# A change to a kernel

A Trainium2 kernel in raw Bass. Each change is traced through the code before it is run; then its result is given, and at the end why.

## The inputs

From the reference program:

~~~python
kernel_name = 'mk_conv_preact_d2_conv_nchw256_r2_909901'
_drawn_inputs = setup_inputs
def setup_inputs(seed: int=0):
    np.random.seed(seed)
    _w = jnp.asarray
    def _rec_inputs():
        import jax
        import jax.numpy as jnp
        _gk = jax.random.key(seed)
        x = -0.000125 + 0.9999 * jax.random.normal(jax.random.fold_in(_gk, 1), (2, 128, 128, 128), jnp.float32)
        return x
    x = _rec_inputs()
    def _L0_conv_setup():
        import jax, jax.numpy as jnp
        import numpy as np
        DIM = 128
        NUM_HEADS = 16
        WS = 8
        key = jax.random.key(seed)
        ks = jax.random.split(key, 6)
        B, C, H, W = (2, DIM, 128, 128)
        std = 1.0 / np.sqrt(C)
        x = jax.random.normal(ks[0], (B, C, H, W), dtype=jnp.float32)
        ac_w = jax.random.normal(ks[1], (C,), dtype=jnp.float32) * std
        ac_b = jax.random.normal(ks[2], (C,), dtype=jnp.float32) * 0.01
        qkv_w = jax.random.normal(ks[3], (3 * C, C), dtype=jnp.float32) * std
        proj_w = jax.random.normal(ks[4], (C, C), dtype=jnp.float32) * std
        proj_b = jax.random.normal(ks[5], (C,), dtype=jnp.float32) * 0.01
        return {'x': x, 'ac_w': ac_w, 'ac_b': ac_b, 'qkv_w': qkv_w, 'proj_w': proj_w, 'proj_b': proj_b}
    _L0_conv_all = _L0_conv_setup()
    _L0_conv_in = {k: v for k, v in _L0_conv_all.items() if k in ('ac_w', 'ac_b', 'qkv_w', 'proj_w', 'proj_b')}
    del _L0_conv_all
    def _L1_conv_setup():
        import jax, jax.numpy as jnp
        import numpy as np
        key = jax.random.key(seed)
        k1, k2, k3 = jax.random.split(key, 3)
        B, C, H, Wd = (16, 128, 56, 56)
        inp = jax.random.normal(k1, (B, C, H, Wd), dtype=jnp.float32)
        W = jax.random.normal(k2, (C, C, 3, 3), dtype=jnp.float32) / np.sqrt(C * 9)
        bias = jax.random.uniform(k3, (C, 1, 1), dtype=jnp.float32)
        return {'inp': inp, 'W': W, 'bias': bias}
    _L1_conv_all = _L1_conv_setup()
    _L1_conv_in = {k: v for k, v in _L1_conv_all.items() if k in ('W', 'bias')}
    del _L1_conv_all
    return {'x': x, 'L0_conv_ac_w': _L0_conv_in['ac_w'], 'L0_conv_ac_b': _L0_conv_in['ac_b'], 'L0_conv_qkv_w': _L0_conv_in['qkv_w'], 'L0_conv_proj_w': _L0_conv_in['proj_w'], 'L0_conv_proj_b': _L0_conv_in['proj_b'], 'L1_conv_W': _L1_conv_in['W'], 'L1_conv_bias': _L1_conv_in['bias']}
def setup_inputs(seed=0):
    import zlib
    import numpy as np
    out = dict(_drawn_inputs(seed))
    spreads = {}
    factors = {'L0_conv_ac_b': 40.345, 'L0_conv_proj_b': 5.661}
    for name, (base, spread) in spreads.items():
        noise = np.random.default_rng([zlib.crc32(name.encode()), seed]).standard_normal(out[name].shape)
        drawn = base * np.exp(spread * noise) if base else spread * noise
        out[name] = jnp.asarray(drawn.astype(out[name].dtype))
    for name, factor in factors.items():
        out[name] = (out[name] * factor).astype(out[name].dtype)
    return out
~~~

## The kernel

This version passes the check below. Parts that the changes do not touch are left out, as marked.

~~~python
from contextlib import ExitStack
import concourse.bass as bass
from concourse import mybir
F32 = mybir.dt.float32
F16 = mybir.dt.float16
ALU = mybir.AluOpType
ACT = mybir.ActivationFunctionType
AX = mybir.AxisListType
P = 128
BATCH = 2
C = 128
SIDE = 128
PIX = SIDE * SIDE
HEADS, HD, WS = 16, 8, 8
WIN = WS * WS
GROUPS, GC = 32, 4
EPS = 1e-5
UW = 8
UT = UW * WIN
UCOL = UW * WS
ACROSS = SIDE // UCOL
UNITS = PIX // UT
HR, HG, HJ = 2, 4, 2
PAIRS = UW // 2
PARTS = 3
ROWS = HJ * HD * PARTS
HROWS = HD * PARTS
HP = HEADS // 2
# ... lines 29 to 36 stand in the diff
CONV_SCALE = 256.0
TINY = 1e-12
CROWS = 8
CUNITS = SIDE // CROWS
HALO = CROWS + 2
# ... lines 42 to 44 left out
ROW_TAPS = 3
MATS = PLANES * ROW_TAPS
LOADS = 8
AHEAD = 4
def build(nc, x, ac_w, ac_b, qkv_w, proj_w, proj_b, conv_w, conv_b, out):
    stackd = nc.dram_tensor("stack_scratch", [BUFS, 2, P, PARTS, UT], F16, kind="Internal").ap()
    ctx = ExitStack()
    with ctx:
# ... lines 53 to 62 stand in the diff
        w_hi = sb("w_hi", [P, 3, P], F16)
        w_lo = sb("w_lo", [P, 3, P], F16)
        pw = sb("pw", [P, P])
        c_hi = sb("c_hi", [P, MATS, P], F16)
        c_lo = sb("c_lo", [P, MATS, P], F16)
        adds = sb("adds", [P, HJ, VC])
# ... lines 69 to 71 left out
        st = sb("st", [P, UNITS, 6])
        sc = sb("sc", [P, 24])
        cf = sb("cf", [P, 12])
# ... lines 75 to 77 left out
        m_pair = sb("m_pair", [PAIRS * HEADS, 2, P], F16)
# ... lines 79 to 81 left out
        aff = part(0, 512)
        gpre = part(512, 512)
        g32 = part(1024, 512)
        qk = part(1536, 1024).bitcast(F16).rearrange("p (s t) -> p s t", s=4)
        probs = part(2560, 2 * 1024).rearrange("p (s t) -> p s t", s=2)
        guess = [part(4608 + HALF * h, HALF) for h in range(2)]
        o_n = part(5120, 512)
# ... lines 89 to 104 left out
        ps = ctx.enter_context(nc.psum_tensor("ps", [P, 8, 512], F32))
        S_B, ST_B, PV_B, GA, GB = 0, 2, 4, 6, 7
        M_B = PV_B + 1
        NORM = 0
        names = {}
        def sem(name, per=1):
            s = ctx.enter_context(nc.semaphore(name))
            names[name] = (s, per)
            return s
        aff_done = sem("aff_done"); gpre_done = sem("gpre_done"); g32_done = sem("g32_done")
        g_hi_done = sem("g_hi_done"); g_lo_done = sem("g_lo_done")
        q_done = sem("q_done"); k_done = sem("k_done"); v_done = sem("v_done")
        q_hi_done = sem("q_hi_done"); q_lo_done = sem("q_lo_done")
# ... lines 118 to 125 stand in the diff
        st_done = sem("st_done", 4); exp_done = sem("exp_done", 4); pv_done = sem("pv_done", 4)
        ln_done = sem("ln_done", 2); guess_done = sem("guess_done", 2)
        scaled_out = sem("scaled_out", 2); near_out = sem("near_out", 2); less_done = sem("less_done", 2); o_done = sem("o_done", 2)
        proj_done = sem("proj_done"); res_done = sem("res_done"); x1_done = sem("x1_done")
        bn_done = sem("bn_done")
        cx_done = sem("cx_done"); even_planes = sem("even_planes", 2); odd_planes = sem("odd_planes", 2)
        x_hi_done = sem("x_hi_done", PLANES); x_lo_done = sem("x_lo_done", PLANES)
        conv_done = sem("conv_done", PLANES); m0_out = sem("m0_out"); m1_out = sem("m1_out"); m2_out = sem("m2_out", 2)
# ... lines 134 to 137 left out
        pool_set = sem("pool_set"); pe_step = sem("pe_step"); act_step = sem("act_step")
# ... lines 139 to 145 left out
        def after(eng, s, unit, k=None):
            name = next(n for n, (h, _) in names.items() if h is s)
            per = names[name][1]
            eng.wait_ge(s, unit * per + (AHEAD * per + (per if k is None else k)))
            if eng is nc.sync:
                settle(eng)
        def settle(eng):
            eng.sem_inc(settled, 1)
        def pixels(u):
# ... lines 155 to 173 stand in the diff
            with eng.Fori(0, (CUNITS - 4) // 2) as t:
                one(t * 2 + 2, 0, False, False)
                one(t * 2 + 3, 1, False, False)
            for t in range(CUNITS - 2, CUNITS):
                one(t, t % 2, False, t == CUNITS - 1)
        def peeled(i, k):
            return isinstance(i, int) and i == k
# ... lines 181 to 186 left out
        def v_heads(e):
            rows = slice(64 * e, 64 * e + 64)
            return ps[rows, GA, :].rearrange("p (a j d) -> p a j d", j=HJ, d=HD)
        def v_columns(e, buf):
            return v_ext[64 * e:64 * e + 64, buf, :, :, :, HD * e:HD * e + HD].rearrange("p w a j d -> p (w a) j d")
        A_SLOPE, A_OFF, A_MEAN, C_SLOPE, C_OFF = 0, 1, 2, 3, 4
        S_QKV, S_CONV, R_QKV, R_CONV, R_EXP, R_RES, R_MINUS = 0, 1, 2, 3, 4, 5, 6
        @block.sync
        def _(sp):
            sp.dma_start(raw_qkv, qkv_w.rearrange("(t d) c -> d t c", t=3)).then_inc(w_in, 16)
            for c in range(2):
                sp.dma_start(raw_proj.rearrange("o (a j c d) -> o a j c d", j=HJ, c=2, d=HD)[:, :, :, c, :],
                             proj_w.rearrange("o (a c j d) -> o a c j d", c=2, j=HJ, d=HD)[:, :, c, :, :]).then_inc(w_in, 16)
            sp.dma_start(raw_conv, conv_w.rearrange("o i h w -> o i (h w)")).then_inc(w_in, 16)
            for i, v in enumerate((ac_w, ac_b, proj_b)):
                sp.dma_start(vecs[:, i:i + 1], v.rearrange("(c a) -> c a", a=1)).then_inc(w_in, 16)
            sp.dma_start(vecs[:, 3:4], conv_b.rearrange("c a b -> c (a b)")).then_inc(w_in, 16)
# ... lines 204 to 258 stand in the diff
                    after(sp, cadd_done, n)
                    after(sp, out_done, n - 1)
                    sp.dma_start(out[b, :, bass.ds(t * CROWS, CROWS), :], c_out[par][:, :, :]).then_inc(out_done, 16)
                def conv_one(t, par, top, bottom):
                    n = t + b * CUNITS
                    def refill(s, event):
                        sp.dma_start(img[:, bass.ds(s * CROWS, CROWS), :],
                                     x[b + 1, :, bass.ds(s * CROWS, CROWS), :]).then_inc(event, 16)
# ... lines 267 to 282 left out
        def _(pool):
# ... lines 284 to 291 left out
            pool.wait_ge(pool_set, 4)
            g.affine_select(out=ident[:, :], in_=ident[:, :], compare_op=ALU.not_equal, fill=1.0,
                            base=0, pattern=[[-1, P]], channel_multiplier=1).then_inc(pool_set, 1)
            pool.wait_ge(pool_set, 5)
            sv = share[:, :].rearrange("p (a c) -> p a c", c=GC)
            g.affine_select(out=sv, in_=sv, compare_op=ALU.is_ge, fill=0.0,
                            base=0, pattern=[[-GC, GROUPS], [0, GC]], channel_multiplier=1).then_inc(pool_set, 1)
            pool.wait_ge(pool_set, 6)
# ... lines 300 to 322 stand in the diff
                        after(pool, near_out, d, h + 1)
                        after(pool, proj_done, d - 1)
                        settle(pool)
                        g.tensor_scalar(near[h], near[h], -2.0, None, ALU.add).then_inc(less_done, 1)
# ... lines 327 to 343 stand in the diff
                iterations(pool, b, one, late=last_unit if b else None)
                def residual(t, n, par, strip=None):
                    after(pool, m3_out, n)
                    after(pool, m2_out, n)
                    x1 = img[:, bass.ds(t * CROWS, CROWS), :] if strip is None else strip[:, :, :]
                    g.tensor_tensor(c_out[par][:, :, :], c_out[par][:, :, :], x1, ALU.add).then_inc(cadd_done, 1)
# ... lines 350 to 379 left out
        def _(act):
# ... lines 381 to 388 left out
            a.copy(w_hi[:, :, :], ps[:, 0, 0:3 * P].rearrange("p (t d) -> p t d", t=3)).then_inc(act_step, 1)
            act.wait_ge(pe_step, 4)
            a.copy(pw[:, :], ps[:, 1, 0:P]).then_inc(act_step, 1)
            for j in range(MATS // 4):
                act.wait_ge(pe_step, 5 + j)
                a.copy(c_hi[:, 4 * j:4 * j + 4, :], ps[:, 2 + j, :].rearrange("p (t d) -> p t d", d=P)).then_inc(act_step, 1)
# ... lines 395 to 401 stand in the diff
                        after(act, pv_done, d, p - 1)
                        a.activation(probs[:, p % 2, :], ps[:, ST_B:ST_B + 2, :].rearrange("p w t -> p (w t)"), ACT.Exp,
                                     scale=ws[:, R_EXP:R_EXP + 1]).then_inc(exp_done, 1)
                    def guesses(d, h):
                        after(act, pv_done, d, 2 * h + 2)
                        after(act, scaled_out, d - 1, h + 1)
                        after(act, near_out, d - 1, h + 1)
# ... lines 409 to 465 stand in the diff
                    after(act, conv_done, n, 2)
                    after(act, out_done, n - 2)
                    a.activation(outputs(c_out[par], 1), ps[:, PLANES * par + 1, :], ACT.Identity,
                                 scale=ws[:, R_CONV:R_CONV + 1], bias=vecs[:, 3:4]).then_inc(m1_out, 1)
                def conv_one(t, par, top, bottom):
# ... lines 471 to 497 left out
        def _(dve):
# ... lines 499 to 563 left out
            for b in range(BATCH):
                gm, r, t0, t1 = norm(2 * b)
                link(v.tensor_tensor(t0, r, vecs[:, 0:1], ALU.mult))
                link(v.tensor_tensor(t1, t0, gm, ALU.mult))
                link(v.tensor_tensor(sc[:, 9:10], vecs[:, 1:2], t1, ALU.subtract))
                link(v.tensor_tensor(cf[:, A_SLOPE:A_SLOPE + 1], t0, r, ALU.mult))
# ... lines 570 to 617 stand in the diff
                        v.scalar_tensor_tensor(out=gpre.rearrange("p (r c) -> p r c", r=WS),
                                               in0=img[:, bass.ds(row, WS), bass.ds(col, UCOL)],
# ... lines 620 to 632 stand in the diff
                link(v.tensor_copy(cf[:, C_SLOPE:C_SLOPE + 1], r))
                link(v.tensor_tensor(t0, gm, r, ALU.mult))
                v.tensor_scalar(cf[:, C_OFF:C_OFF + 1], t0, -1.0, None, ALU.mult).then_inc(coef_ready, 1)
                dve.wait_ge(coef_ready, 2 * b + 2)
# ... lines 637 to 642 left out
                def outputs_of(n, par, steps=(0, 1, 2, 3)):
                    for step in steps:
                        m, to, old, col, event = sums_of[step]
# ... lines 646 to 708 left out
        def _(pe):
# ... lines 710 to 722 left out
            for q in range(MATS):
                i, k = divmod(q, ROW_TAPS)
                src = mixed[:, i - 1, k, :] if i in (1, 2) else raw_conv[:, :, 3 * k + (0 if i == 0 else 2)]
                mm = t_.transpose(ps[:, 2 + q // 4, (q % 4) * P:(q % 4 + 1) * P], src, ident[:, :])
                if q % 4 == 3:
                    mm.then_inc(pe_step, 1)
            def norm_mean(k):
                pe.wait_ge(aggr_done, k + 1)
                t_.matmul(ps[:, NORM, 0:1], share[:, :], sc[:, 0:1], start=True, stop=True).then_inc(gmean_done, 1)
            def norm_variance(k):
                pe.wait_ge(dev_done, k + 1)
                t_.matmul(ps[:, NORM, 1:2], share[:, :], sc[:, 3:4], start=True, stop=True).then_inc(gvar_done, 1)
            def three(o, lhs_hi, lhs_lo, rhs_hi, rhs_lo, first=True, last=True):
                t_.matmul(o, lhs_hi, rhs_hi, start=first, stop=False)
                t_.matmul(o, lhs_lo, rhs_hi, start=False, stop=False)
                return t_.matmul(o, lhs_hi, rhs_lo, start=False, stop=last)
# ... lines 739 to 752 stand in the diff
                            l_hi, l_lo = g_hi[:, mb, tok], g_lo[:, mb, tok]
                            for k, (lhs, rhs) in enumerate(((l_hi, r_hi), (l_lo, r_hi), (l_hi, r_lo))):
                                for e in range(2):
# ... lines 756 to 772 stand in the diff
                        settle(pe)
                        for w in range(2):
                            tok = slice((2 * p + w) * WIN, (2 * p + w + 1) * WIN)
                            for g in range(HG):
                                h, c = g // 2, g % 2
                                for r in range(HR):
# ... lines 779 to 789 stand in the diff
                            after(pe, v_out, d)
# ... lines 791 to 797 stand in the diff
                            at = (p % 2) * P + w * WIN
                            for j in range(HJ):
                                for k, col in strips:
                                    col += 256 * w + WIN * j
                                    t_.matmul(ps[32 * k:32 * k + 32, PV_B + p // 2, at:at + WIN],
                                              v_pair(md, 2 * p + w, k)[:, 2 * HD * j:2 * HD * j + VC], probs[:, p % 2, col:col + WIN],
                                              start=(j == 0), stop=(j == HJ - 1))
                        at = HALF + (p % 2) * P
                        for j in range(HJ):
                            for k, col in strips:
                                both = probs[:, p % 2, :].rearrange("p (x q) -> p x q", q=256)
                                col = col % 256 + WIN * j
                                mm = t_.matmul(ps[32 * k:32 * k + 32, PV_B + p // 2, at:at + P],
# ... lines 811 to 872 stand in the diff
                def conv_one(t, par, top, bottom):
                    n = t + b * CUNITS
                    for i in range(PLANES):
                        bank = PLANES * par + i
                        after(pe, x_lo_done, n, i + 1)
                        after(pe, (m0_out, m1_out, m2_out, m3_out)[i], n - 2)
                        for k in range(ROW_TAPS):
                            q = i * ROW_TAPS + k
                            mm = three(ps[:, bank, :], c_hi[:, q, :], c_lo[:, q, :],
                                       x_hi[:, i, k:k + CROWS, :], x_lo[:, i, k:k + CROWS, :],
                                       first=(k == 0), last=(k == ROW_TAPS - 1))
# ... lines 884 to 908 left out
~~~

## The check

Each version is built for the chip and then run in the instruction-level simulator with its race detector on. The run must end, and the outputs must be finite and agree with the reference within bounds. A version can fail by a data race, a semaphore race, a deadlock, NaN or inf, wrong values, a read of memory that it has not written, or a refusal by the build. The simulator fills memory that was never written with NaN and refuses most reads of bytes that still belong to an earlier tile.

## Change 1, to the kernel above

~~~diff
--- before.py
+++ after.py
@@ -29,8 +29,7 @@
 VC = 4 * HD
 HALF = 256
 BUFS = 3
-TWO = 2
-TURN = 6
+FIRST = 4
 G_MAX = 6.0
 PAIR_MAX = 4096.0
 QKV_SCALE = PAIR_MAX / (G_MAX * C)
@@ -53,10 +52,8 @@
         def sb(name, shape, dt=F32):
             return ctx.enter_context(nc.sbuf_tensor(name, shape, dt))
         img = sb("img", [P, SIDE, SIDE])
-        q_pl = sb("q_pl", [P, TWO, HG, UT], F16)
-        k_bd = sb("k_bd", [P, TWO, HG, HJ, UT], F16)
-        k_pl = sb("k_pl", [P, TWO, HG, UT], F16)
-        q_bd = sb("q_bd", [P, TWO, HG, HJ, UT], F16)
+        k_pl = sb("k_pl", [P, BUFS, HG, UT], F16)
+        q_bd = sb("q_bd", [P, BUFS, HG, HJ, UT], F16)
         v_ext = sb("v_ext", [P, BUFS, UW, HP // HJ, HJ, VC])
         g_hi = sb("g_hi", [P, BUFS, UT], F16)
         g_lo = sb("g_lo", [P, BUFS, UT], F16)
@@ -118,8 +115,7 @@
         k_hi_done = sem("k_hi_done"); k_lo_done = sem("k_lo_done")
         v_out = sem("v_out", 2)
         q_sent = sem("q_sent", 32); k_sent = sem("k_sent", 32)
-        qc_in = sem("qc_in", 32); kc_in = sem("kc_in", 64)
-        qd_in = sem("qd_in", 64); kd_in = sem("kd_in", 32)
+        q_in = sem("q_in", 64); k_in = sem("k_in", 32)
         s_done = sem("s_done", 4); max_done = sem("max_done", 4)
         mt_done = sem("mt_done"); m_hi_done = sem("m_hi_done"); m_lo_done = sem("m_lo_done")
         m_in = sem("m_in", 64)
@@ -155,19 +151,17 @@
             return (u // ACROSS) * WS, (u % ACROSS) * UCOL
         block = ctx.enter_context(nc.Block())
         def iterations(eng, b, one, late=None):
-            def active(i):
-                return {s for s, lead in (("G", 4), ("H", 3), ("B", 2), ("C", 1), ("D", 0), ("E", -1), ("R", -2))
-                        if 0 <= i + lead < UNITS}
-            first, turns = 2, (UNITS - 6) // TURN
-            for i in range(-4, first):
-                if i == -2 and late:
+            def live_at(i):
+                return lambda lead: 0 <= i + lead < UNITS
+            for i in range(-FIRST, FIRST):
+                if i == 1 - FIRST and late:
                     late()
-                one(i, i % TURN, active(i))
-            with eng.Fori(0, turns) as t:
-                for k in range(TURN):
-                    one(t * TURN + (first + k), (first + k) % TURN, active(first))
-            for i in range(first + turns * TURN, UNITS + 2):
-                one(i, i % TURN, active(i))
+                one(i, i % BUFS, live_at(i))
+            with eng.Fori(0, (UNITS - 2 * FIRST) // BUFS) as t:
+                for k in range(BUFS):
+                    one(t * BUFS + (FIRST + k), (FIRST + k) % BUFS, live_at(FIRST))
+            for i in range(UNITS - FIRST, UNITS + FIRST):
+                one(i, i % BUFS, live_at(i))
         def conv_units(eng, b, one):
             one(0, 0, True, False)
             one(1, 1, False, False)
@@ -204,55 +198,42 @@
             rows = SIDE // LOADS
             for i in range(LOADS):
                 sp.dma_start(img[:, rows * i:rows * i + rows, :], x[0, :, rows * i:rows * i + rows, :]).then_inc(x_in[i], 16)
-            sp.wait_ge(pool_set, 10)
+            sp.wait_ge(pool_set, 9)
             for b in range(BATCH):
-                def one(i, m, on):
+                def one(i, m, live):
                     n = i + b * UNITS
-                    def write(d, which):
-                        lo, hi, sent = ((q_lo_done, q_hi_done, q_sent), (k_lo_done, k_hi_done, k_sent))[which]
-                        after(sp, lo, d)
-                        after(sp, hi, d)
-                        to = stackd[(m + 2) % BUFS, which]
+                    def write(which, lo, hi, sent):
+                        after(sp, lo, n + 3)
+                        after(sp, hi, n + 3)
+                        to = stackd[m, which]
                         sp.dma_start(to[:, 0:2, :], qk[:, 2 * which:2 * which + 2, :]).then_inc(sent, 16)
                         sp.dma_start(to[:, 2, :], qk[:, 1 + which, :]).then_inc(sent, 16)
-                    def plain(to, src, event):
-                        rows = src.rearrange("(r g a) s t -> r (a s) g t", r=HR, g=HG)
+                    if live(1):
+                        mb = (m + 1) % BUFS
+                        after(sp, m_hi_done, n + 1)
+                        after(sp, m_lo_done, n + 1)
+                        after(sp, st_done, n + 1 - BUFS)
                         for r in range(HR):
-                            sp.dma_start(to[64 * r:64 * r + ROWS, :, :], rows[r]).then_inc(event, 16)
-                    def spread(to, src, event):
-                        rows = src.rearrange("(r g j d) s t -> r j (d s) g t", r=HR, g=HG, j=HJ)
+                            for k in range(2):
+                                at = 64 * r + ROWS + k
+                                sp.dma_start(q_bd[at:at + 1, mb, :, :, :].rearrange("o g j (p t) -> o (g j p) t", p=PAIRS),
+                                             m_pair[32 * r:32 * r + 32, k, :]).then_inc(m_in, 16)
+                    if live(3):
+                        after(sp, q_in, n + 2)
+                        after(sp, k_in, n + 2)
+                        write(0, q_lo_done, q_hi_done, q_sent)
+                        write(1, k_lo_done, k_hi_done, k_sent)
+                        after(sp, st_done, n + 3 - BUFS)
+                        after(sp, q_sent, n + 3)
+                        q_rows = stackd[m, 0].rearrange("(r g j d) s t -> r j (d s) g t", r=HR, g=HG, j=HJ)
                         for r in range(HR):
                             for j in range(HJ):
                                 at = 64 * r + HROWS * j
-                                sp.dma_start(to[at:at + HROWS, :, j, :], rows[r, j]).then_inc(event, 16)
-                    if "D" in on:
-                        after(sp, m_hi_done, n)
-                        after(sp, m_lo_done, n)
-                        after(sp, st_done, n - TWO)
+                                sp.dma_start(q_bd[at:at + HROWS, m, :, j, :], q_rows[r, j]).then_inc(q_in, 16)
+                        after(sp, k_sent, n + 3)
+                        k_rows = stackd[m, 1].rearrange("(r g a) s t -> r (a s) g t", r=HR, g=HG)
                         for r in range(HR):
-                            for k in range(2):
-                                at = 64 * r + ROWS + k
-                                sp.dma_start(q_bd[at:at + 1, m % TWO, :, :, :].rearrange("o g j (p t) -> o (g j p) t", p=PAIRS),
-                                             m_pair[32 * r:32 * r + 32, k, :]).then_inc(m_in, 16)
-                    if "B" in on:
-                        after(sp, qd_in, n)
-                        after(sp, kd_in, n)
-                        write(n + 2, 1)
-                        write(n + 2, 0)
-                        after(sp, kc_in, n + 1)
-                        after(sp, qc_in, n + 1)
-                        after(sp, k_sent, n + 2)
-                        after(sp, s_done, n)
-                        spread(k_bd[:, m % TWO, :, :, :], stackd[(m + 2) % BUFS, 1], kc_in)
-                        after(sp, q_sent, n + 2)
-                        plain(q_pl[:, m % TWO, :, :], stackd[(m + 2) % BUFS, 0], qc_in)
-                    if "C" in on:
-                        if "B" not in on:
-                            after(sp, qd_in, n)
-                            after(sp, kd_in, n)
-                        after(sp, st_done, n + 1 - TWO)
-                        spread(q_bd[:, (m + 1) % TWO, :, :, :], stackd[(m + 1) % BUFS, 0], qd_in)
-                        plain(k_pl[:, (m + 1) % TWO, :, :], stackd[(m + 1) % BUFS, 1], kd_in)
+                            sp.dma_start(k_pl[64 * r:64 * r + ROWS, m, :, :], k_rows[r]).then_inc(k_in, 16)
                 iterations(sp, b, one)
                 def store(t, par):
                     n = t + b * CUNITS
@@ -300,23 +281,21 @@
             g.affine_select(out=sv, in_=sv, compare_op=ALU.is_ge, fill=0.0,
                             base=GC - 1, pattern=[[GC, GROUPS], [0, GC]], channel_multiplier=-1).then_inc(pool_set, 1)
             pool.wait_ge(pool_set, 7)
-            g.memset(k_bd[:, :, :, :, :].bitcast(F32), 0.0).then_inc(pool_set, 1)
+            g.memset(q_bd[:, :, :, :, :].bitcast(F32), 0.0).then_inc(pool_set, 1)
             pool.wait_ge(pool_set, 8)
-            g.memset(q_bd[:, :, :, :, :].bitcast(F32), 0.0).then_inc(pool_set, 1)
+            g.memset(k_pl[:, :, :, :], -PAIR_MAX).then_inc(pool_set, 1)
             pool.wait_ge(pool_set, 9)
-            g.memset(k_pl[:, :, :, :], -PAIR_MAX).then_inc(pool_set, 1)
+            g.memset(v_ext[:, :, :, :, :, :], 0.0).then_inc(pool_set, 1)
             pool.wait_ge(pool_set, 10)
-            g.memset(v_ext[:, :, :, :, :, :], 0.0).then_inc(pool_set, 1)
+            g.memset(adds[:, :, :], 0.0).then_inc(pool_set, 1)
             pool.wait_ge(pool_set, 11)
-            g.memset(adds[:, :, :], 0.0).then_inc(pool_set, 1)
-            pool.wait_ge(pool_set, 12)
             for j in range(HJ):
                 for c in range(2):
                     at = 2 * HD * j + HD * c
                     g.memset(adds[64 * c:64 * c + 64, j, at:at + HD], 1.0).then_inc(pool_set, 1)
-                    pool.wait_ge(pool_set, 13 + 2 * j + c)
+                    pool.wait_ge(pool_set, 12 + 2 * j + c)
             for b in range(BATCH):
-                def one(i, m, on):
+                def one(i, m, live):
                     n = i + b * UNITS
                     def quotient(d, h):
                         after(pool, scaled_out, d, h + 1)
@@ -327,17 +306,17 @@
                         after(pool, less_done, d, h + 1)
                         settle(pool)
                         g.tensor_tensor(o_n[:, HALF * h:HALF * h + HALF], near[h], scaled[h], ALU.mult).then_inc(o_done, 1)
-                    if "H" in on:
+                    if live(3):
                         after(pool, g_hi_done, n + 3)
-                        g.tensor_tensor(g_lo[:, m % BUFS, :], g32, g_hi[:, m % BUFS, :], ALU.subtract).then_inc(g_lo_done, 1)
-                    if "E" in on:
+                        g.tensor_tensor(g_lo[:, m, :], g32, g_hi[:, m, :], ALU.subtract).then_inc(g_lo_done, 1)
+                    if live(-1):
                         quotient(n - 1, 0)
-                    if "R" in on:
+                    if live(-2):
                         row, col = pixels(i - 2)
                         here = img[:, bass.ds(row, WS), bass.ds(col, UCOL)]
                         after(pool, res_done, n - 2)
                         g.tensor_tensor(here, here, res.rearrange("p (r c) -> p r c", r=WS), ALU.add).then_inc(x1_done, 1)
-                    if "E" in on:
+                    if live(-1):
                         quotient(n - 1, 1)
                 def last_unit():
                     residual(CUNITS - 1, b * CUNITS - 1, 1, kept[1])
@@ -395,7 +374,7 @@
             for b in range(BATCH):
                 root(2 * b)
                 act.preload_act_table_set("natural_log_exp_and_others")
-                def one(i, m, on):
+                def one(i, m, live):
                     n = i + b * UNITS
                     def exps(d, p):
                         after(act, st_done, d, p + 1)
@@ -409,57 +388,45 @@
                         a.activation(guess[h], ps[:, PV_B + h, HALF:2 * HALF], ACT.Ln).then_inc(ln_done, 1)
                         after(act, ln_done, d, h + 1)
                         a.activation(guess[h], guess[h], ACT.Exp, scale=-1.0).then_inc(guess_done, 1)
-                    if "D" in on:
-                        after(act, mt_done, n)
-                        after(act, m_in, n - 1)
+                    if live(2):
+                        if peeled(i, -2) and b == 0:
+                            act.wait_ge(pool_set, 10)
+                        after(act, v_done, n + 2)
+                        after(act, pv_done, n + 2 - BUFS)
+                        for e in range(2):
+                            a.copy(v_columns(e, (m + 2) % BUFS), v_heads(e)).then_inc(v_out, 1)
+                    if live(3):
+                        after(act, k_done, n + 3)
+                        after(act, k_sent, n + 2)
+                        a.copy(qk[:, 2, :], ps[:, GB, :]).then_inc(k_hi_done, 1)
+                    if live(0):
+                        exps(n, 1)
+                    if live(1):
+                        after(act, mt_done, n + 1)
+                        after(act, m_in, n)
                         a.mul(m_pair[:, 0, :], ps[0:PAIRS * HEADS, M_B, 0:P], 1.0 / PAIR_MAX).then_inc(m_hi_done, 1)
-                    if "B" in on:
-                        after(act, k_done, n + 2)
-                        after(act, k_sent, n + 1)
-                        a.copy(qk[:, 2, :], ps[:, GB, :]).then_inc(k_hi_done, 1)
-                    if "E" in on:
-                        exps(n - 1, 2)
-                    if "B" in on:
-                        after(act, q_done, n + 2)
-                        after(act, q_sent, n + 1)
+                    if live(3):
+                        after(act, q_done, n + 3)
+                        after(act, q_sent, n + 2)
                         a.copy(qk[:, 1, :], ps[:, GA, :]).then_inc(q_hi_done, 1)
-                    if "R" in on:
-                        after(act, proj_done, n - 2)
-                        after(act, x1_done, n - 3)
+                    if live(0):
+                        exps(n, 2)
+                        guesses(n, 0)
+                        exps(n, 3)
+                    if live(4):
+                        after(act, g32_done, n + 4)
+                        after(act, v_done, n + 4 - BUFS)
+                        a.copy(g_hi[:, (m + 4) % BUFS, :], g32).then_inc(g_hi_done, 1)
+                    if live(-1):
+                        after(act, proj_done, n - 1)
+                        after(act, x1_done, n - 2)
                         a.activation(res.rearrange("p (y n x) -> p n y x", y=WS, n=UW),
                                      ps[:, GB, :].rearrange("p (n y x) -> p n y x", y=WS, n=UW), ACT.Identity,
                                      scale=ws[:, R_RES:R_RES + 1], bias=vecs[:, 2:3]).then_inc(res_done, 1)
-                    if "E" in on:
-                        guesses(n - 1, 0)
-                        exps(n - 1, 3)
-                    if "B" in on:
-                        mb = (m + 2) % BUFS
-                        if peeled(i, -2) and b == 0:
-                            act.wait_ge(pool_set, 11)
-                        after(act, v_done, n + 2)
-                        after(act, pv_done, n + 2 - BUFS)
-                        for e in range(2):
-                            a.copy(v_columns(e, mb), v_heads(e)).then_inc(v_out, 1)
-                    if "H" in on:
-                        after(act, g32_done, n + 3)
-                        after(act, v_done, n)
-                        if peeled(i, -2) and b:
-                            after(act, cadd_done, b * CUNITS - 1)
-                        a.copy(g_hi[:, m % BUFS, :], g32).then_inc(g_hi_done, 1)
-                    if "D" in on:
-                        exps(n, 0)
-                    if "G" in on:
-                        row, col = pixels(i + 4)
-                        if peeled(i, -4):
-                            act.wait_ge(coef_ready, 2 * b + 1)
-                            after(act, x_lo_done, b * CUNITS - 1)
-                        after(act, gpre_done, n + 3)
-                        a.activation(aff.rearrange("p (r c) -> p r c", r=WS), img[:, bass.ds(row, WS), bass.ds(col, UCOL)],
-                                     ACT.Identity, scale=cf[:, A_SLOPE:A_SLOPE + 1], bias=cf[:, A_OFF:A_OFF + 1]).then_inc(aff_done, 1)
-                    if "D" in on:
-                        exps(n, 1)
-                    if "E" in on:
-                        guesses(n - 1, 1)
+                    if live(0):
+                        guesses(n, 1)
+                    if live(1):
+                        exps(n + 1, 0)
                 iterations(act, b, one, late=(lambda: first_out(b * CUNITS - 1, 1)) if b else None)
                 root(2 * b + 1)
                 def first_out(n, par):
@@ -570,48 +537,51 @@
                 link(v.tensor_tensor(cf[:, A_OFF:A_OFF + 1], sc[:, 9:10], r, ALU.mult))
                 v.tensor_copy(cf[:, A_MEAN:A_MEAN + 1], gm).then_inc(coef_ready, 1)
                 dve.wait_ge(coef_ready, 2 * b + 1)
-                def one(i, m, on):
+                def one(i, m, live):
                     n = i + b * UNITS
                     def scale(d, h):
                         after(dve, guess_done, d, h + 1)
                         after(dve, o_done, d - 1, h + 1)
                         v.tensor_tensor(scaled[h], ps[:, PV_B + h, 0:HALF], guess[h], ALU.mult).then_inc(scaled_out, 1)
                         v.tensor_tensor(near[h], ps[:, PV_B + h, HALF:2 * HALF], guess[h], ALU.mult).then_inc(near_out, 1)
-                    def row_max(p):
-                        after(dve, s_done, n + 1, p + 1)
+                    def row_max(d, p):
+                        after(dve, s_done, d, p + 1)
                         if p == 0:
-                            after(dve, mt_done, n)
+                            after(dve, mt_done, d - 1)
                         v.tensor_reduce(m_all[:, 0, :, p],
                                         ps[:, S_B:S_B + 2, :].rearrange("p r (a k) -> p (r a) k", k=WIN), AX.X,
                                         ALU.max).then_inc(max_done, 1)
                     if peeled(i, 0) and b:
                         after(dve, out_done, b * CUNITS - 1)
-                    if "D" in on:
-                        after(dve, m_hi_done, n)
-                        v.scalar_tensor_tensor(out=m_pair[:, 1, :], in0=ps[0:PAIRS * HEADS, M_B, 0:P], scalar=1.0 / PAIR_MAX,
-                                               in1=m_pair[:, 0, :], op0=ALU.mult, op1=ALU.subtract).then_inc(m_lo_done, 1)
-                    if "C" in on:
-                        row_max(0)
-                    if "B" in on:
-                        after(dve, k_hi_done, n + 2)
-                        v.tensor_tensor(qk[:, 3, :], ps[:, GB, :], qk[:, 2, :], ALU.subtract).then_inc(k_lo_done, 1)
-                    if "B" in on:
-                        after(dve, q_hi_done, n + 2)
-                        v.tensor_tensor(qk[:, 0, :], ps[:, GA, :], qk[:, 1, :], ALU.subtract).then_inc(q_lo_done, 1)
-                    if "C" in on:
-                        row_max(1)
-                    if "E" in on:
+                    if live(3):
+                        after(dve, gpre_done, n + 3)
+                        after(dve, g_lo_done, n + 2)
+                        v.tensor_scalar(g32.rearrange("p (n y x) -> p y n x", n=UW, y=WS),
+                                        gpre.rearrange("p (y n x) -> p y n x", y=WS, n=UW),
+                                        0.0, G_MAX, ALU.max, ALU.min).then_inc(g32_done, 1)
+                    if live(-1):
                         scale(n - 1, 0)
-                    if "C" in on:
-                        row_max(2)
-                    if "R" in on:
-                        row, col = pixels(i - 2)
-                        after(dve, x1_done, n - 2)
-                        v.bn_stats(st[:, bass.ds(i - 2, 1), :].rearrange("p a s -> p (a s)"),
+                    if live(1):
+                        row_max(n + 1, 1)
+                    if live(4):
+                        row, col = pixels(i + 4)
+                        if peeled(i, -4):
+                            after(dve, x_lo_done, b * CUNITS - 1)
+                        after(dve, gpre_done, n + 3)
+                        v.tensor_scalar(aff.rearrange("p (r c) -> p r c", r=WS), img[:, bass.ds(row, WS), bass.ds(col, UCOL)],
+                                        cf[:, A_SLOPE:A_SLOPE + 1], cf[:, A_OFF:A_OFF + 1], ALU.mult, ALU.add).then_inc(aff_done, 1)
+                    if live(-4):
+                        row, col = pixels(i - 4)
+                        after(dve, x1_done, n - 4)
+                        v.bn_stats(st[:, bass.ds(i - 4, 1), :].rearrange("p a s -> p (a s)"),
                                    img[:, bass.ds(row, WS), bass.ds(col, UCOL)]).then_inc(bn_done, 1)
-                    if "C" in on:
-                        row_max(3)
-                    if "G" in on:
+                    if live(1):
+                        row_max(n + 1, 2)
+                    if live(-1):
+                        scale(n - 1, 1)
+                    if live(1):
+                        row_max(n + 1, 3)
+                    if live(4):
                         row, col = pixels(i + 4)
                         after(dve, aff_done, n + 4)
                         after(dve, g32_done, n + 3)
@@ -620,13 +590,17 @@
                                                scalar=cf[:, A_MEAN:A_MEAN + 1],
                                                in1=aff.rearrange("p (r c) -> p r c", r=WS),
                                                op0=ALU.subtract, op1=ALU.mult).then_inc(gpre_done, 1)
-                        after(dve, gpre_done, n + 4)
-                        after(dve, g_lo_done, n + 3)
-                        v.tensor_scalar(g32.rearrange("p (n y x) -> p y n x", n=UW, y=WS),
-                                        gpre.rearrange("p (y n x) -> p y n x", y=WS, n=UW),
-                                        0.0, G_MAX, ALU.max, ALU.min).then_inc(g32_done, 1)
-                    if "E" in on:
-                        scale(n - 1, 1)
+                    if live(1):
+                        after(dve, m_hi_done, n + 1)
+                        v.scalar_tensor_tensor(out=m_pair[:, 1, :], in0=ps[0:PAIRS * HEADS, M_B, 0:P], scalar=1.0 / PAIR_MAX,
+                                               in1=m_pair[:, 0, :], op0=ALU.mult, op1=ALU.subtract).then_inc(m_lo_done, 1)
+                    if live(3):
+                        after(dve, k_hi_done, n + 3)
+                        v.tensor_tensor(qk[:, 3, :], ps[:, GB, :], qk[:, 2, :], ALU.subtract).then_inc(k_lo_done, 1)
+                        after(dve, q_hi_done, n + 3)
+                        v.tensor_tensor(qk[:, 0, :], ps[:, GA, :], qk[:, 1, :], ALU.subtract).then_inc(q_lo_done, 1)
+                    if live(2):
+                        row_max(n + 2, 0)
                 iterations(dve, b, one, late=(lambda: outputs_of(b * CUNITS - 1, 1)) if b else None)
                 after(dve, bn_done, (b + 1) * UNITS - 1)
                 gm, r, t0, t1 = norm(2 * b + 1)
@@ -739,14 +713,13 @@
             norm_mean(0)
             norm_variance(0)
             for b in range(BATCH):
-                def one(i, m, on):
+                def one(i, m, live):
                     n = i + b * UNITS
-                    mb = (m + 2) % BUFS
-                    me = (m - 1) % BUFS
                     def project(which, bank, event):
                         three(ps[:, bank, :], w_hi[:, which, :], w_lo[:, which, :],
-                              g_hi[:, mb, :], g_lo[:, mb, :]).then_inc(event, 1)
+                              g_hi[:, m, :], g_lo[:, m, :]).then_inc(event, 1)
                     def v_rows():
+                        mb = (m + 2) % BUFS
                         r_hi, r_lo = (r[:, 2, :].rearrange("p (a c x) -> p a c x", c=2, x=HJ * HD) for r in (w_hi, w_lo))
                         for w in range(UW):
                             tok = slice(w * WIN, (w + 1) * WIN)
@@ -756,17 +729,19 @@
                                     mm = t_.matmul(ps[64 * e:64 * e + 64, GA, tok], lhs, rhs[:, :, e, :],
                                                    start=(k == 0), stop=(k == 2))
                         mm.then_inc(v_done, 1)
-                    def scores(p):
-                        after(pe, max_done, n + 1, p)
+                    def scores(d, md, p):
+                        after(pe, max_done, d, p)
                         settle(pe)
                         for g in range(HG):
-                            for w in range(2):
-                                tok = slice((2 * p + w) * WIN, (2 * p + w + 1) * WIN)
-                                for r in range(HR):
-                                    rows = slice(64 * r, 64 * r + ROWS)
-                                    mm = t_.matmul(ps[64 * w:64 * w + 64, S_B + r, g * P:g * P + P],
-                                                   q_pl[rows, (m + 1) % TWO, g, tok], k_bd[rows, (m + 1) % TWO, g, :, tok],
-                                                   start=True, stop=True)
+                            for j in range(HJ):
+                                for w in range(2):
+                                    tok = slice((2 * p + w) * WIN, (2 * p + w + 1) * WIN)
+                                    at = g * P + j * WIN
+                                    for r in range(HR):
+                                        rows = slice(64 * r, 64 * r + ROWS)
+                                        mm = t_.matmul(ps[64 * w:64 * w + 64, S_B + r, at:at + WIN],
+                                                       q_bd[rows, md, g, j, tok], k_pl[rows, md, g, tok],
+                                                       start=True, stop=True)
                         mm.then_inc(s_done, 1)
                     def scores_t(d, md, p):
                         after(pe, exp_done, d, p)
@@ -779,11 +754,11 @@
                                     rows = slice(64 * r, 64 * r + ROWS + 2)
                                     at = w * 256 + h * P
                                     mm = t_.matmul(ps[64 * c:64 * c + 64, ST_B + r, at:at + P],
-                                                   k_pl[rows, md % TWO, g, tok], q_bd[rows, md % TWO, g, :, tok],
+                                                   k_pl[rows, md, g, tok], q_bd[rows, md, g, :, tok],
                                                    start=True, stop=True)
                         mm.then_inc(st_done, 1)
                     def v_pair(md, w, k):
-                        return v_ext[:, md % BUFS, w, k, :, :].rearrange("p j y -> p (j y)")
+                        return v_ext[:, md, w, k, :, :].rearrange("p j y -> p (j y)")
                     def weigh(d, md, p):
                         after(pe, exp_done, d, p + 1)
                         if p == 0:
@@ -791,7 +766,7 @@
                         if p % 2 == 0:
                             after(pe, scaled_out, d - 1, p // 2 + 1)
                             after(pe, near_out, d - 1, p // 2 + 1)
-                        if p == 2 and "D" in on:
+                        if p == 2 and live(1):
                             after(pe, m_lo_done, d + 1)
                         strips = [(2 * r + a, 512 * r + P * a) for r in range(HR) for a in range(2)]
                         for w in range(2):
@@ -811,62 +786,62 @@
                                                adds[:, j, :], both[:, 2 * (k // 2):2 * (k // 2) + 2, col:col + WIN],
                                                start=(j == 0), stop=(j == HJ - 1))
                         mm.then_inc(pv_done, 1)
-                    def output(d):
-                        after(pe, o_done, d)
-                        t_.matmul(ps[:, GB, :], pw[:, :], o_n, start=True, stop=True).then_inc(proj_done, 1)
-                    me = (m - 1) % TURN
-                    if "B" in on:
-                        after(pe, g_lo_done, n + 2)
-                        after(pe, res_done, n - 3)
-                        if "R" not in on:
-                            after(pe, k_lo_done, n + 1)
-                        if peeled(i, -2) and b:
+                    if live(-1):
+                        weigh(n - 1, (m - 1) % BUFS, 3)
+                    if live(0):
+                        after(pe, m_in, n)
+                        scores_t(n, m, 0)
+                    if live(1):
+                        scores(n + 1, (m + 1) % BUFS, 2)
+                    if live(2):
+                        after(pe, q_lo_done, n + 2)
+                        v_rows()
+                    if live(3):
+                        after(pe, g_lo_done, n + 3)
+                        if live(-2):
+                            after(pe, res_done, n - 2)
+                        else:
+                            after(pe, k_lo_done, n + 2)
+                        if peeled(i, -3) and b:
                             after(pe, m3_out, b * CUNITS - 1)
                         project(1, GB, k_done)
-                    if "C" in on:
-                        after(pe, qc_in, n + 1)
-                        after(pe, kc_in, n + 1)
-                        scores(0)
-                    if "E" in on:
-                        weigh(n - 1, me, 1)
-                        scores_t(n - 1, me, 2)
-                    if "B" in on:
-                        after(pe, v_out, n + 1)
+                    if live(0):
+                        scores_t(n, m, 1)
+                    if live(1):
+                        scores(n + 1, (m + 1) % BUFS, 3)
+                    if live(0):
+                        weigh(n, m, 0)
+                    if live(3):
+                        after(pe, v_out, n + 2)
                         project(0, GA, q_done)
-                    if "C" in on:
-                        scores(1)
-                    if "E" in on:
-                        weigh(n - 1, me, 2)
-                    if "R" in on:
-                        if "B" in on:
-                            after(pe, k_lo_done, n + 2)
-                        after(pe, res_done, n - 3)
-                        output(n - 2)
-                    if "E" in on:
-                        scores_t(n - 1, me, 3)
-                    if "B" in on:
-                        after(pe, q_lo_done, n + 2)
-                        v_rows()
-                    if "C" in on:
-                        scores(2)
-                    if "E" in on:
-                        weigh(n - 1, me, 3)
-                    if "D" in on:
-                        after(pe, m_in, n)
-                        after(pe, qd_in, n)
-                        after(pe, kd_in, n)
-                        scores_t(n, m, 0)
-                    if "C" in on:
-                        scores(3)
-                    if "D" in on:
-                        weigh(n, m, 0)
-                        scores_t(n, m, 1)
-                    if "C" in on:
-                        after(pe, scaled_out, n - 1)
-                        after(pe, near_out, n - 1)
+                    if live(1):
+                        if live(-1):
+                            after(pe, scaled_out, n - 1)
+                            after(pe, near_out, n - 1)
+                        else:
+                            after(pe, m_lo_done, n)
                         after(pe, max_done, n + 1)
                         t_.transpose(ps[:, M_B, 0:P], m_all[:, :, :, :].rearrange("p e h a -> p (e h a)"),
                                      ident[:, :]).then_inc(mt_done, 1)
+                    if live(0):
+                        scores_t(n, m, 2)
+                        weigh(n, m, 1)
+                    if live(2):
+                        after(pe, q_in, n + 2)
+                        after(pe, k_in, n + 2)
+                        scores(n + 2, (m + 2) % BUFS, 0)
+                    if live(-1):
+                        if live(3):
+                            after(pe, k_lo_done, n + 3)
+                        else:
+                            after(pe, res_done, n - 2)
+                        after(pe, o_done, n - 1)
+                        t_.matmul(ps[:, GB, :], pw[:, :], o_n, start=True, stop=True).then_inc(proj_done, 1)
+                    if live(0):
+                        scores_t(n, m, 3)
+                        weigh(n, m, 2)
+                    if live(2):
+                        scores(n + 2, (m + 2) % BUFS, 1)
                 iterations(pe, b, one)
                 norm_mean(2 * b + 1)
                 norm_variance(2 * b + 1)
~~~

### Trace

1. The diff, in order.
- Constants: `TWO`, `TURN` go and `FIRST = 4` comes.
- SBUF: `q_pl`, `k_bd` go; `k_pl`, `q_bd` get three slots.
- Semaphores: `qc_in`, `kc_in`, `qd_in`, `kd_in` become `q_in` (64), `k_in` (32).
- `iterations`: range -4..35, period 3, `late` moved from -2 to -3.
- Sync: one load of `q_bd`, `k_pl` per unit, at lead 3; m rows at lead 1; start wait `pool_set` 9.
- Pool: one memset fewer, counts renumbered.
- Act: new stage order, `g_hi` at lead 4, `aff` gone, the `cadd_done` wait gone.
- DVE: takes `aff`; `g32` moves to lead 3 at the top; bn moves to lead -4.
- PE: scores read `q_bd` and `k_pl`, in 64-column pieces; new order and bank guards.

2. Space. Before: 8192 + 16384 + 8192 + 16384 = 49152 bytes per partition. After: `k_pl` 3\*4\*512\*2 = 12288 and `q_bd` 24576, 36864 in all. It shrinks.

3. Loop cover. `UNITS` = 16384/512 = 32. The peeled part is -4..3, the Fori has (32-8)//3 = 8 trips of 3, i = 4..27, and the tail is 28..35. In the Fori, lead 4 reaches unit 31 and lead -4 starts at 0. `bn_stats` of unit 31 falls at i = 35. Slots (4+k)%3 match i%3.

4. `pool_set`: q_bd 8, k_pl 9, v_ext 10, adds 11, then four memsets to 15 with waits 12..15. Sync's 9 covers both tensors it loads, and Act's 10 covers `v_ext`. Any other `pool_set` waits in the unprinted PE preamble cannot be judged.

5. Do the new scores give the same layout? The stationary is `q_bd[rows, md, g, j, tok]`, [48, 64], zero outside the 24 rows of j; the moving operand is `k_pl[rows, md, g, tok]`, [48, 64]. Output goes to columns g\*128 + j\*64. Parts pair as (lo,hi,hi) against (hi,lo,hi). Row tile r writes bank `S_B + r`, so two row tiles never share a bank; each matmul starts and stops, so nothing accumulates. The values match the old ones.

6. Is slot m rewritten too early? Unit n+3 uses slot n%3, and sync has `after(sp, st_done, n + 3 - BUFS)`, all `scores_t` of unit n. Those follow `scores` of n in PE order, and the skill's TensorE page has matmuls complete in program order. The m rows wait for `st_done` n-2. `q_in` gets 4\*16 and `k_in` 2\*16, and both are waited in full before the next unit's increments.

7. PSUM. GA: v(n+2) waits `q_lo_done` n+2, q(n+3) waits `v_out` n+2. GB: k(n+3) waits `res_done` n-2, and the output matmul of n-1 waits `k_lo_done` n+3. Bank 5: the transpose waits `scaled_out`, `near_out` n-1, and `weigh(n,2)` waits `m_lo_done` n+1. These are covered.

8. Steady-state cycle? Act at n blocks in `g_hi` on `g32_done` n+4, which DVE issues at the top of n+1. DVE's iteration n needs from Act only `m_hi` n+1, `k_hi` n+3 and `q_hi` n+3, all before `g_hi` in Act's order, plus `s_done` of unit n+2, part 0, which PE reaches with `exps(n,1)` done. So the steady state advances.

9. Removed `cadd_done` wait on Act. `g_hi` of batch 1's unit 1 waits on `g32` of unit 1, which waits on `g_lo` of unit 0, and Pool issues that after `last_unit()` at -3. For that write the path replaces the old wait. `exps(0,0)` of batch 1 now precedes DVE's `out_done` wait at i = 0; whether `probs` overlays `c_out` is in left-out lines, so that stays open.

10. Batch boundary, b = 1. Every engine calls `one(-4)` first, then `late()` at i = 1 - 4 = -3, then `one(-3)`. For Act, `late` is `first_out(15, 1)`; for DVE it is `outputs_of(15, 1)`.
- Act, `one(-4)`, n = 28: only `live(4)` holds, so it runs `after(act, g32_done, n + 4)`, unit 32, value 32+4+1 = 37. Batch 0 leaves 4 + 32 = 36.
- The 37th increment comes from DVE's `live(3)` block at i = -3, since `live(3)` is false at -4. DVE's `one(-4)` issues only `aff` and `gpre` of unit 32.
- Between the two stands DVE's `outputs_of(15, 1)`.

11. Does `outputs_of(15, 1)` need Act's `first_out(15, 1)`? Its wait lines are left out. The printed lines show Act writing `outputs(c_out[par], 1)` from plane 1 with scale and bias and raising `m1_out`. The DVE table has fields `to, old`, a sum onto older content. Pool's residual reads and updates the whole of `c_out[par]` after `m3_out` and `m2_out` only, never waiting on `m0_out` or `m1_out`. That passing order holds only if the DVE sums come after Act's writes of the same unit. So DVE must wait on Act's output for unit 15.

12. Is Act's output for unit 15 issued earlier? It is deferred to `late`, which is after Act's `one(-4)`. Act is stuck in `one(-4)` on `g32_done`. So Act waits for DVE's g32(32), DVE waits in `outputs_of(15, 1)` for Act's `first_out(15, 1)`, and that sits behind Act's wait. The loop closes.

13. Was this cycle present before? There, `g32` was issued in the same `"G"` block as `gpre`, at DVE i = -4; Act's `g_hi(0)` at i = -3 was met by it, and `late` ran at -2. Moving `g32` one iteration later while `late` moved one earlier put the deferred outputs between them. Batch 0 has `late` None and is unaffected.

14. Can anything else free it? PE and Pool do not raise `g32_done`, `m0_out` or `m1_out`. Pool at -3 waits in `last_unit` on `m3_out`, sync on `cadd_done` 15, and PE on `g_lo_done` 32; all stay behind it.

15. Weighing: the batch 1 prologue cycle holds on every schedule, given the inferred DVE wait on Act. The possible `probs` overlay conflict would come only later. The forecast is that batch 0 runs through and the kernel then stops at the start of batch 1 in a deadlock.

Verdict before the run: it deadlocks (chance of passing: 13 in 100).

### Result

The version deadlocked.

~~~text
DeadlockException: Deadlock detected!
simulate(): machine quiescent with 5 timeline(s) still parked — deadlock:
  Core 0: DVE waits for ACT, ACT waits for DVE.
  The program has branches, so an instruction said to be still to come may never run.
  Core 0: DVE is stuck at I-4950 (EventSemaphore, just before kernel.py:622): m1_out (Sem143) is 19 and must be >= 20. ACT I-3033 (Activation, kernel.py:435) would add 1, but comes 3 instructions after I-3029, where ACT is stuck; 6 more instructions would add to it.
  Core 0: ACT is stuck at I-3029 (EventSemaphore, just before kernel.py:419): g32_done (Sem102) is 36 and must be >= 37. DVE I-4963 (TensorScalarPtr, kernel.py:559) would add 1, but comes 9 instructions after I-4950, where DVE is stuck; 10 more instructions would add to it.
  Core 0: PL is stuck at I-1721 (EventSemaphore, just before kernel.py:328): m3_out (Sem145) is 19 and must be >= 20. DVE I-4960 (TensorScalarPtr, kernel.py:622) would add 1, but comes 7 instructions after I-4950, where DVE is stuck; 6 more instructions would add to it.
  Core 0: SP is stuck at I-672 (EventSemaphore, just before kernel.py:242): cadd_done (Sem146) is 19 and must be >= 20. PL I-1722 (TensorTensor, kernel.py:328) would add 1, but comes 1 instruction after I-1721, where PL is stuck; 6 more instructions would add to it.
  Core 0: PE is stuck at I-10501 (EventSemaphore, just before kernel.py:710): g_lo_done (Sem104) is 36 and must be >= 37. PL I-1724 (TensorTensor, kernel.py:311) would add 1, but comes 2 instructions after I-1721, where PL is stuck; 10 more instructions would add to it.
~~~

## Trying a fix

Steps 10 to 12 found it: ACT's g32_done 36 of 37 is step 10's wait, DVE's m1_out 19 of 20 step 11's. Act's output must precede `one(-4)`. Step 9's probable `probs` overlay needs DVE's `out_done` wait at -1.

~~~diff
--- before.py
+++ after.py
@@ -428,5 +428,7 @@
                     if live(1):
                         exps(n + 1, 0)
-                iterations(act, b, one, late=(lambda: first_out(b * CUNITS - 1, 1)) if b else None)
+                if b:
+                    first_out(b * CUNITS - 1, 1)
+                iterations(act, b, one)
                 root(2 * b + 1)
                 def first_out(n, par):
@@ -552,5 +554,5 @@
                                         ps[:, S_B:S_B + 2, :].rearrange("p r (a k) -> p (r a) k", k=WIN), AX.X,
                                         ALU.max).then_inc(max_done, 1)
-                    if peeled(i, 0) and b:
+                    if peeled(i, -1) and b:
                         after(dve, out_done, b * CUNITS - 1)
                     if live(3):
~~~

`first_out` now needs only conv 15 and store 13, so m1_out reaches 20 before `g_hi` blocks; DVE, Pool and sync then advance. The moved wait precedes `m_lo_done` of unit 0, which gates `exps(0,0)`; store 15 precedes sync's batch 1 loop, so it closes no cycle. Counts and space stay. The left-out overlays of `c_out`, and the removed `cadd_done` wait, remain the main risk of a race behind this deadlock. Chance of passing: 77 in 100.

The patched version passed the check.

The run confirms that issuing `first_out` ahead of ACT's batch 1 iterations removes the deadlock, and no race showed (simulator only, not run on a chip). That hunk cures the fault. The second adds order no message asked for: "needs DVE's `out_done` wait" and "probable" guess at left-out lines, since step 9 calls the overlay "open". It does restore an order that the kernel before the change had: there the `out_done` wait stood ahead of `m_lo_done` of batch 1's unit 0. Whether that order is still needed rests on left-out lines, and the run does not show it.

## Why change 1 failed

The deciding rule is issue order, read from the code: an engine reaches its waits in stream order, so deferred work may not stand behind a wait that another engine satisfies only after using that work. Before the change, `g32` shared the `"G"` block with `gpre`, ahead of every `late`. The Trainium skill page "Debugging Trainium Hangs" names unsatisfiable semaphore waits as a cause of hangs, so a chip would hang as well.

The trace in hindsight. The forecast before the first run was right, by the true cause; steps 10 to 12 decided it. Step 11 rested on left-out wait lines of `outputs_of`, and the message bears it out.

Step 8 is false in "needs from Act only": DVE's iteration n also runs `scale(n - 1, h)`, which waits on `guess_done` of unit n-1. ACT issues those guesses in its iteration n-1, so the conclusion stands.

Step 6's "slot n%3" holds only for batch 0: the slot is `m`, i % 3, and in batch 1 n = i + 32. For the first three units of batch 1 the awaited `st_done` is not that of the slot's last reader, but sync has by then waited for batch 0's convolution outputs, which PE computes after all of that batch's scores.

Step 10's "Every engine" is too wide: `iterations(pe, b, one)` and `iterations(sp, b, one)` pass no `late`. The two engines of the cycle do.

Step 13 omits that `g_hi` moved from lead 3 to lead 4, which the cycle also needs.

The `probs` overlay doubt of step 9 is not settled by the run: the patched version moves DVE's `out_done` wait to -1, ahead of the `m_lo_done` that leads to the first `exps` of batch 1. The unprinted `pool_set` waits of step 4 blocked nothing.

To carry over. When a software pipeline's stages change lead and deferred work from the previous batch is issued at a fixed prologue iteration, list each engine's prologue order. Check that no engine waits, ahead of its own deferred work, for an increment that another engine issues only after consuming that work.
